# A change to a kernel

A Trainium2 kernel in raw Bass. Each change is traced through the code before it is run; then its result is given, and at the end why.

## The inputs

From the reference program:

~~~python
kernel_name = 'mk_vit_tower_d1_tok_img256_r4_666a66'
~~~

The reference program's inputs, by name, type and shape:

~~~text
x: float32 [8, 64, 56, 56]
L0_tok_W1: float32 [576, 64]
L0_tok_b1: float32 [64]
L0_tok_W2: float32 [64, 576]
L0_tok_b2: float32 [576]
L0_tok_W3: float32 [576, 64]
L0_tok_b3: float32 [64]
L0_attn_nu_log: float32 [128]
L0_attn_theta_log: float32 [128]
L0_attn_gamma_log: float32 [128]
L0_attn_B_re: float32 [128, 64]
L0_attn_B_im: float32 [128, 64]
L0_attn_C_re: float32 [64, 128]
L0_attn_C_im: float32 [64, 128]
L0_attn_D: float32 [64, 64]
L0_ffn_Wr: float32 [64, 8]
L0_ffn_br: float32 [8]
L0_ffn_W1: float32 [8, 64, 64]
L0_ffn_b1: float32 [8, 64]
L0_ffn_g1: float32 [8, 64]
L0_ffn_be1: float32 [8, 64]
L0_ffn_m1: float32 [8, 64]
L0_ffn_v1: float32 [8, 64]
L0_ffn_W2: float32 [8, 64, 64]
L0_ffn_b2: float32 [8, 64]
L0_ffn_g2: float32 [8, 64]
L0_ffn_be2: float32 [8, 64]
L0_ffn_m2: float32 [8, 64]
L0_ffn_v2: float32 [8, 64]
L0_ffn_Wo: float32 [8, 64, 64]
L0_ffn_bo: float32 [8, 64]
~~~

## The kernel

This version passes the check below. Parts that the changes do not touch are left out, as marked.

~~~python
from contextlib import ExitStack
import concourse.bass as bass
from concourse import mybir
F32 = mybir.dt.float32
F32R = mybir.dt.float32r
I32 = mybir.dt.int32
ALU = mybir.AluOpType
ACT = mybir.ActivationFunctionType
AX_X = mybir.AxisListType.X
NB, C, HH, WW = 8, 64, 56, 56
PAIRS = HH // 2
TOK = NB * WW
TAPS = 9
NS = 128
T = 4
J = WW // T
BJ = NB * J
CH = 2 * J
# ... lines 19 to 23 left out
LAST = 5
# ... lines 25 to 39 left out
CONST_AT = {"ident": (128, 0, 128), "emask": (32, 128, 8), "ehalf": (32, 136, 128),
            "pmask": (32, 264, 2), "dup8": (8, 266, 32)}
# ... lines 42 to 47 stand in the diff
    bank, back, i = g_bank(parity, idx), 0, idx - 1
    while back < 3:
        while i >= 0:
            kind, k = G_TILES[i]
            if g_bank((parity + back) % 2, i) == bank and valid(it - back - LAG[kind]):
                return kind, k, it - back - LAG[kind]
# ... lines 54 to 56 left out
def drive(eng, body, before=None):
    for it in range(FULL):
        if before and it in before:
            before[it]()
        body(it, it % 2)
# ... lines 62 to 68 stand in the diff
        eng.wait_ge(sem, per * step + (per if n is None else n))
def middle(ap, axis, n):
# ... lines 71 to 74 left out
def build(nc, d, out):
    with ExitStack() as ctx:
        def sb(name, shape, dt=F32):
            return ctx.enter_context(nc.sbuf_tensor(name, shape, dt))
        def sem(name):
# ... lines 80 to 85 stand in the diff
            return consts[0:rows, at:at + columns]
        ident, emask, ehalf, pmask, dup8 = (constant(n) for n in CONST_AT)
        ehalf_r = sb("ehalf_r", [32, 128], F32R)
        w_conv = sb("w_conv", [128, 4, 128])
        w_convC = sb("w_convC", [128, 2, C])
# ... lines 91 to 93 left out
        w2raw = sb("w2raw", [128, C * TAPS])
# ... lines 95 to 100 left out
        w_mixA = sb("w_mixA", [128, 8, C])
        w_mixB = sb("w_mixB", [128, 128])
        b3col = sb("b3col", [128, 1])
        logs = sb("logs", [128, 3])
# ... lines 105 to 116 left out
        g_in = sb("g_in", [128, T, 2, 128])
        w_in_hi = sb("w_in_hi", [128, 2, T, NS], F32R)
        w_in_lo = sb("w_in_lo", [128, 2, T, NS], F32R)
        c_raw = sb("c_raw", [C, 2, NS])
        d_raw = sb("d_raw", [C, 2, C])
        ct = sb("ct", [128, 3, C])
        w_st = sb("w_st", [128, 2, T, C])
        w_lag = sb("w_lag", [128, T, C])
# ... lines 125 to 148 left out
        xa = sb("xa", [128, 2, NB, WW + 2])
        xb = sb("xb", [128, 2, NB, WW])
        xc = sb("xc", [128, 2, 2, NB, WW])
        xa_hi = sb("xa_hi", [128, NB, WW + 2], F32R)
# ... lines 153 to 155 left out
        gate = sb("gate", [128, 4, TOK])
# ... lines 157 to 177 left out
        lsub = sb("lsub", [WW, 16])
        lexp = sb("lexp", [WW, 16])
# ... lines 180 to 189 left out
        z1_hi = sb("z1_hi", [128, 4, TOK], F32R)
        z1_lo = sb("z1_lo", [128, 4, TOK], F32R)
# ... lines 192 to 202 stand in the diff
        x_in = [sem("x_in0"), sem("x_in1")]
        stored = [sem("stored0"), sem("stored1")]
        (conv_done, h1_ready, s_done, gate_ready, gated_ready, mix_part, h_ready,
         ft_done, sq_ready, ssum_ready, var_ready, rstd_ready, xnt_ready, bt_done, xn_ready,
         u_done, m_ready, uin_ready, carry_a, carry_b, carry_ready, z_ready, n_ready, st_ready, y_done, h2_ready,
         fsum_ready, rt_done, lmax_ready, lsub_ready, lexp_ready, lsum_ready, lrec_ready, wtok_ready, wt_done, wmask_ready,
         wts_ready, wb_done, wbs_ready, l1_done, z1_ready, l2_done, z2_ready, l3_part, fin_ready,
         ot_done, out_ready) = [sem(n) for n in (
# ... lines 211 to 213 left out
             "h2_ready", "fsum_ready", "rt_done", "lmax_ready", "lsub_ready", "lexp_ready", "lsum_ready", "lrec_ready", "wtok_ready",
# ... lines 215 to 230 left out
        w1v = d["L0_tok_W1"].rearrange("(c ki kj) n -> c ki kj n", ki=3, kj=3)
        w3v = d["L0_tok_W3"].rearrange("(c ki kj) n -> c ki kj n", ki=3, kj=3)
        halves = (slice(0, 64), slice(64, 128))
        other = (halves[1], halves[0])
        def gate_input(k, r):
# ... lines 236 to 242 stand in the diff
        def x_arrived(eng, s, q):
            eng.wait_ge(x_in[q], 64 * s + (128 - 64 * q))
        @block.sync
        def _(sp):
            def load_x(s, q):
                if not valid(s):
                    return
                if not (isinstance(s, int) and s < 2):
                    after(sp, conv_done, s - 2)
                    after(sp, gated_ready, s - 2, 9)
                below = xz_view() if isinstance(s, int) and s == PAIRS - 1 else x_rows[0][s + 1]
                above = xz_view() if isinstance(s, int) and s == 0 else x_rows[1][s - 1]
                for half in range(2):
                    sp.dma_start(xa[halves[half], q, :, 1:WW + 1], x_rows[half][s]).then_inc(x_in[q], 16)
                    sp.dma_start(xb[halves[half], q, :, 0:WW - 1], (below, above)[half][:, :, 1:WW]).then_inc(x_in[q], 16)
                for par, row in ((0, above), (1, below)):
                    sp.dma_start(xc[0:64, par, q, :, 1:WW], row[:, :, 0:WW - 1]).then_inc(x_in[q], 16)
                    sp.dma_start(xc[64:128, par, q], row).then_inc(x_in[q], 16)
            def xz_view():
# ... lines 262 to 268 stand in the diff
                ld("ssm", c_raw[:, k, :], d[f"L0_attn_C_{n}"])
                ld("ssm", b_raw[:, k], twice(d[f"L0_attn_B_{n}"], 1))
            ld("ssm", d_raw[:], twice(d["L0_attn_D"], 1))
            for w, src in (("conv", w1v), ("mix", w3v)):
                for half, col, ki in ((0, 0, 1), (0, 1, 0), (1, 0, 2), (1, 1, 1)):
                    if w == "conv":
# ... lines 275 to 285 stand in the diff
            for k, n in enumerate(("b1", "m1", "be1", "b2", "m2", "be2", "g1", "g2", "v1", "v2")):
                ld("ffn", praw[NQ * k:NQ * k + NQ, :], d[f"L0_ffn_{n}"].rearrange("(q e) h -> q (e h)", e=2))
            for hf in halves:
                ld("ffn", w_l1[hf, :].rearrange("p (e h) -> p e h", e=NE), d["L0_ffn_W1"].rearrange("e d h -> d e h"))
            ld("ffn", wr_raw[:], twice(d["L0_ffn_Wr"]))
            w2v = d["L0_ffn_W2"].rearrange("(q e) h k -> e h q k", e=2)
            for e in range(2):
                ld("ffn", w_l2[halves[e], :, halves[e]], w2v[e])
            ld("ffn", w_l3[:], d["L0_ffn_Wo"].rearrange("(q e) h k -> (e h) q k", e=2))
            ld("ffn", bo_raw[:], d["L0_ffn_bo"])
            ld("ffn", br_row[:], twice(d["L0_ffn_br"].rearrange("(o e) -> o e", o=1), 1))
            def store(s, q):
                if valid(s):
                    after(sp, out_ready, s)
                    for par in range(2):
                        sp.dma_start(o_rows[par][s], ostage[:, q, par, :]).then_inc(stored[q], 16)
            def body_io(it, q):
                s = it + 1
                if not isinstance(s, int) or s >= 2:
                    load_x(s, (q + 1) % 2)
                store(it - 5, (q + 1) % 2)
            for it in range(FULL):
                body_io(it, it % 2)
# ... lines 309 to 315 stand in the diff
        @block.gpsimd
        def _(pool):
            fills = [(xa[:, :, :, 0:1], 0.0), (xa[:, :, :, WW + 1:WW + 2], 0.0), (xb[:, :, :, WW - 1:WW], 0.0),
                     (xc[0:64, :, :, :, 0:1], 0.0), (w_conv[0:64, 3, 0:64], 0.0), (w_conv[64:128, 3, 64:128], 0.0),
                     (w_mixB[0:64, 0:64], 0.0), (w_mixB[64:128, 64:128], 0.0), (w_gateB[0:64, 0:64], 0.0),
# ... lines 321 to 324 left out
            for k, (tile, value) in enumerate(fills):
                nc.gpsimd.memset(tile, value).then_inc(pads_zeroed, 1)
                pool.wait_ge(pads_zeroed, k + 1)
# ... lines 328 to 338 stand in the diff
                nc.gpsimd.tensor_tensor(acol[:].rearrange("p a q -> p (a q)"),
                                        acol[:].rearrange("p a q -> p (a q)"), bnhalf[:], ALU.pow).then_inc(bnpow_ready, 1)
            def body(it, q):
                c, b, y, dd = it, it - 2, it - 3, it - 4
# ... lines 343 to 346 left out
                if valid(c):
                    after(pool, x_split, c)
                    nc.gpsimd.tensor_tensor(xa_lo[:], xa[:, q], xa_hi[:].bitcast(F32), ALU.subtract).then_inc(xlo_ready, 1)
# ... lines 350 to 360 left out
                def low_hidden(k):
                    if valid(dd):
                        after(pool, z1_ready, dd, 8, k + 1)
                        nc.gpsimd.tensor_tensor(z1_lo[:, k % 4, :], z1[:, k % 4, :], z1_hi[:, k % 4, :].bitcast(F32),
                                                ALU.subtract).then_inc(z1lo_ready, 1)
                if valid(b):
# ... lines 367 to 369 left out
                    nc.gpsimd.tensor_tensor(u[:, NB:, 1:], m_cos[:, NB:], m_sin[:, 0:NB], ALU.subtract).then_inc(uin_ready, 1)
                for k in range(SPLIT_FROM, 8):
                    low_hidden(k)
                if valid(b):
                    after(pool, n_ready, b, 2)
                    after(pool, y_done, b - 1)
                    nc.gpsimd.tensor_tensor(xst[:, 0:NB], n_cos[:, 0:NB], n_sin[:, NB:], ALU.subtract).then_inc(st_ready, 1)
# ... lines 377 to 379 left out
        def _(act):
            act.dma_start(consts[:], d["consts"]).then_inc(consts_in, 16)
            act.dma_start(w2raw[:], twice(d["L0_tok_W2"])).then_inc(gate_in, 16)
            act.dma_start(b2raw[:], twice(d["L0_tok_b2"].rearrange("(c k) -> c k", k=TAPS))).then_inc(gate_in, 16)
            act.dma_start(b1col[:], twice(d["L0_tok_b1"].rearrange("(c k) -> c k", k=1))).then_inc(gate_in, 16)
            act.dma_start(b3col[:], twice(d["L0_tok_b3"].rearrange("(c k) -> c k", k=1))).then_inc(gate_in, 16)
            act.wait_ge(angles_ready, 1)
            nc.scalar.activation(trig[:], ang[:, 3, :], ACT.Sin).then_inc(trig_ready, 1)
            act.wait_ge(pads_zeroed, FILLS)
            act.wait_ge(gate_in, 16 * loads["gate"])
            w2t = w2raw[:].rearrange("p (c ki kj) -> p ki kj c", ki=3, kj=3)
            b2t = b2raw[:].rearrange("p (ki kj) -> p ki kj", ki=3)
            wg = w_gate[:, 0:6].rearrange("p (kj k) n -> p k kj n", k=2)
            b2o = b2col[:, 0:6].rearrange("p (kj k) -> p k kj", k=2)
            for par, col, ki in ((0, 0, 1), (0, 1, 2), (1, 0, 0), (1, 1, 1)):
                nc.scalar.copy(wg[:, par, :, halves[col]], w2t[:, ki])
                nc.scalar.activation(b2o[halves[col], par], b2t[halves[col], ki], ACT.Copy, scale=0.5)
            for par, ki in ((0, 0), (1, 2)):
                for kj in range(2):
                    nc.scalar.copy(w_gate[:, 6 + par, halves[kj]], w2t[:, ki, kj])
                    nc.scalar.activation(b2col[halves[kj], 6 + par:7 + par], b2t[halves[kj], ki, kj:kj + 1], ACT.Copy,
                                         scale=0.5)
                nc.scalar.activation(b2col[other[par], 8:9], b2t[other[par], ki, 2:3], ACT.Copy, scale=0.5)
# ... lines 403 to 409 stand in the diff
                    after(act, hcent_ready[ln], s)
                    after(act, ssum_ready[ln], s - 1)
                    nc.scalar.activation(sq[:, ln, :], hcent[:, ln, :], ACT.Square).then_inc(sq_ready[ln], 1)
            def turned_back(ln, s, q, dst):
                if valid(s):
                    after(act, bt_done[ln], s)
                    for par in range(2):
                        v = bank[B_M][halves[par], 0:TOK].rearrange("p (t g) -> p g t", t=T)
                        nc.scalar.copy(dst[halves[par], q, par, :].rearrange("p (g t) -> p g t", t=T), v)\
                            .then_inc(xhi_ready[ln], 1)
            def body(it, q):
                c, a, b, y, dd, f = it, it - 1, it - 2, it - 3, it - 4, it - 5
                r = (q + 1) % 2
                def tanh(k):
                    if valid(a):
                        after(act, s_done, a, 9, k + 1)
                        after(act, gated_ready, a if k >= 4 else a - 1, 9, k - 3 if k >= 4 else k + 6)
# ... lines 427 to 438 stand in the diff
                        act.wait_ge(stored[r], 32 * (((f - 2) if isinstance(f, int) else f - 2) // 2) + 32) \
                            if isinstance(f, int) else act.wait_ge(stored[r], 16 * (f - 2) + (32 if r == 0 else 16))
                    nc.scalar.copy(ostage[:, r].rearrange("p q (t c) -> p t q c", t=T),
                                   bank[B_FY][0:BJ, :].rearrange("p (t q c) -> p t q c", t=T, q=2)).then_inc(out_ready, 1)
# ... lines 443 to 448 stand in the diff
                    after(act, wb_done, dd)
                    after(act, z2_ready, dd - 1, 8)
                    nc.scalar.copy(wbs[:], bank[B_M][:, 0:TOK].rearrange("p (q x) -> p q x", q=8)).then_inc(wbs_ready, 1)
                    after(act, h2c_ready, dd - 1)
                    nc.scalar.copy(csts[:], bank[B_M][:, TOK:TOK + WW]).then_inc(csts_ready, 1)
# ... lines 454 to 460 left out
                if valid(c):
                    after(act, conv_done, c)
                    after(act, s_done, c - 2, 9)
                    for par in range(2):
                        nc.scalar.activation(h1s[halves[par], q, par, :], bank[B_FY][halves[par], 0:TOK], ACT.Relu,
                                             bias=b1col[halves[par], 0:1]).then_inc(h1hi_ready, 1)
                    nc.scalar.activation(h1[:, q, :], bank[B_FY][:, 0:TOK], ACT.Relu, bias=b1col[:, 0:1]).then_inc(h1_ready, 1)
                if valid(a):
                    after(act, mix_part, a, 9)
                    after(act, h2_ready, a - 2)
                    nc.scalar.activation(h[:, r, :], bank[B_HO][:, 0:TOK], ACT.Identity, bias=b3col[:, 0:1]).then_inc(h_ready, 1)
# ... lines 472 to 483 left out
            drive(act, body, {4: lambda: act.wait_ge(ffn_weights, 1)})
        @block.vector
        def _(dve):
            chain = [0]
            def link(ins):
                chain[0] += 1
                ins.then_inc(dve_chain, 1)
                dve.wait_ge(dve_chain, chain[0])
# ... lines 492 to 507 left out
            dve.wait_ge(logs_in, 16 * loads["logs"])
# ... lines 509 to 515 left out
            V.tensor_scalar(ang[:, 3, :], ang[:, 3, :], 3.1415925, -3.1415925, ALU.min, ALU.max).then_inc(angles_ready, 1)
# ... lines 517 to 519 left out
            dve.wait_ge(ssm_in, 16 * loads["ssm"])
            dve.wait_ge(pads_zeroed, FILLS)
            dve.wait_ge(trig_ready, 1)
            def first_term(at, x, s, w):
                return V.tensor_scalar(powers[:, 0:x.shape[1], at:at + w], x, s[0], None, ALU.mult)
            def second_term(dst, at, x, s, w):
                V.scalar_tensor_tensor(dst[:, 0], x[:, 1], s[2], powers[:, 0, at:at + w], ALU.mult, ALU.add)
                ins = V.scalar_tensor_tensor(dst[:, 1], x[:, 0], s[1], powers[:, 1, at:at + w], ALU.mult, ALU.add)
                if dst.shape[1] == 3:
                    ins = V.scalar_tensor_tensor(dst[:, 2], x[:, 0], s[2], powers[:, 2, at:at + w], ALU.mult, ALU.add)
# ... lines 530 to 545 left out
            for m in range(1, 8):
# ... lines 547 to 554 left out
                link(ins)
# ... lines 556 to 559 left out
                if m >= 3:
                    for c, other_c, si in ((0, 1, s[2]), (1, 0, s[1])):
                        dst = rot[:, c, 1 + n:1 + n + w]
                        ins = V.scalar_tensor_tensor(dst, rot[:, other_c, 1:1 + w], si, dst, ALU.mult, ALU.add)
                if m == 3:
                    V.tensor_copy(rot[:, 0, 0:1], stepper[:, 0, 2:3])
                    ins = V.tensor_copy(rot[:, 1, 0:1], stepper[:, 2, 2:3])
# ... lines 567 to 572 stand in the diff
            for k in range(1, T):
                for c, si in ((0, 2), (1, 1)):
                    ins = V.scalar_tensor_tensor(g_in[:, k, c], g_in[:, 0, 1 - c], lam[:, si, k:k + 1], g_in[:, k, c],
                                                 ALU.mult, ALU.add)
            ins.then_inc(g_ready, 1)
            dve.wait_ge(ct_turned, 1)
            V.tensor_copy(ct[:, 0, :], bank[2][:, 0:C])
            V.tensor_copy(ct[:, 2, :], bank[2][:, C:2 * C])
            V.tensor_scalar(ct[:, 1, :], bank[2][:, C:2 * C], -1.0, None, ALU.mult).then_inc(ct_ready, 1)
            dve.wait_ge(ct_ready, 1)
            for t in range(T):
                ins = V.tensor_scalar(w_st[:, :, t, :], ct[:, 0:2, :], lam[:, 0, t + 1:t + 2], None, ALU.mult)
            link(ins)
            for t in range(T):
# ... lines 587 to 602 stand in the diff
                link(V.tensor_copy(pcol[:].rearrange("p a q -> p (a q)"), bank[B_M][:, 0:40]))
                V.tensor_scalar(acol[:], pcol[:, 8:10], BN_EPS, None, ALU.add).then_inc(bnvar_ready, 1)
            def batch_norm_factors():
                dve.wait_ge(bnpow_ready, 1)
                link(V.tensor_tensor(acol[:], acol[:], pcol[:, 6:8], ALU.mult))
                dve.wait_ge(consts_in, 16 * loads["consts"])
                for k in range(2 * NQ):
                    V.tensor_scalar(adiag[:, k, :], ident, acol[:, k // NQ, k % NQ:k % NQ + 1], None, ALU.mult)
                pv = pcol[:, 0:6].rearrange("p (l v) q -> p v l q", v=3)
                link(V.tensor_tensor(pv[:, 0], pv[:, 0], pv[:, 1], ALU.subtract))
                link(V.tensor_tensor(pv[:, 0], pv[:, 0], acol[:], ALU.mult))
                link(V.tensor_tensor(pv[:, 0], pv[:, 0], pv[:, 2], ALU.add))
                V.tensor_copy(c1col[:], pcol[:, 0])
                V.tensor_scalar(nc2col[:], pcol[:, 3], -1.0, None, ALU.mult)
                for e, hf in enumerate(halves):
                    for qq in range(NQ):
                        dst = c2m[hf, qq, :].rearrange("p (r e) -> p r e", r=4)[:, :, 2 * qq + e:2 * qq + e + 1]
                        V.tensor_copy(dst, middle(pcol[hf, 3, qq:qq + 1], 1, 4))
                for k, hf in enumerate(halves):
                    V.tensor_scalar(w_rt[hf, NE * k:NE * k + NE], wr_raw[hf, :], 1.0 / NB, None, ALU.mult)
                V.tensor_copy(ehalf_r[:], ehalf).then_inc(adiag_ready, 1)
            def expert_factors():
                dve.wait_ge(cst_made, 1)
                for k, hf in enumerate(halves):
                    V.tensor_scalar(w_cst[:, hf], bank[B_HO][0:32, 0:C], pmask[:, k:k + 1], None, ALU.mult)
# ... lines 628 to 630 left out
                link(V.tensor_tensor(w_l1[:], w_l1[:], bank[B_M][:], ALU.mult))
            def expert_split():
                V.tensor_copy(w_l2_hi[:], w_l2[:])
# ... lines 634 to 640 stand in the diff
                    after(dve, ft_done[ln], s)
                    V.tensor_reduce(hsum[:, ln, :], ht, AX_X, ALU.add).then_inc(hsum_ready[ln], 1)
                    after(dve, hsum_ready[ln], s)
                    V.scalar_tensor_tensor(hcent[:, ln, :].rearrange("p (g c) -> p g c", c=C), middle(hsum[:, ln, :], 2, C),
                                           -1.0 / C, ht, ALU.mult, ALU.add).then_inc(hcent_ready[ln], 1)
            def channel_sums(ln, s):
                if valid(s):
                    after(dve, sq_ready[ln], s)
                    V.tensor_reduce(ssum[:, ln, :], sq[:, ln, :].rearrange("p (g c) -> p g c", c=C), AX_X, ALU.add)\
                        .then_inc(ssum_ready[ln], 1)
            def variance(ln, s):
                if valid(s):
                    after(dve, ssum_ready[ln], s)
                    after(dve, rstd_ready[ln], s - 1)
                    V.tensor_scalar(varr[:, ln, :], ssum[:, ln, :], 1.0 / C, LN_EPS, ALU.mult, ALU.add)\
                        .then_inc(var_ready[ln], 1)
# ... lines 657 to 663 left out
            def body(it, q):
                c, a, b, y, dd, f = it, it - 1, it - 2, it - 3, it - 4, it - 5
                r = (q + 1) % 2
                def gating(k):
                    if valid(a):
                        after(dve, gate_ready, a, 9, k + 1)
                        after(dve, mix_part, a if k >= 4 else a - 1, 9, k - 3 if k >= 4 else k + 6)
                        V.scalar_tensor_tensor(gated[:, k % 4, :].rearrange("p (b w) -> p b w", b=NB),
                                               gate[:, k % 4, :].rearrange("p (b w) -> p b w", b=NB), 1.0, gate_input(k, r),
                                               ALU.add, ALU.mult).then_inc(gated_ready, 1)
                def low_parts(ln, s, buf, dst):
                    if valid(s):
                        for par in range(2):
# ... lines 677 to 679 left out
                            V.tensor_tensor(lo, v, hi.bitcast(F32), ALU.subtract).then_inc(xn_ready[ln], 1)
                def softmax_max():
                    if valid(dd):
                        lg = bank[B_M][0:WW, 0:16].rearrange("p (r e) -> p r e", r=2)
                        after(dve, rt_done, dd)
                        V.tensor_reduce(lmax[:], lg, AX_X, ALU.max).then_inc(lmax_ready, 1)
                        after(dve, lmax_ready, dd)
                        V.tensor_tensor(lsub[:].rearrange("p (r e) -> p r e", r=2), lg, middle(lmax[:], 2, NE), ALU.subtract)\
                            .then_inc(lsub_ready, 1)
                def softmax_sum():
                    if valid(dd):
                        after(dve, lexp_ready, dd)
                        V.tensor_reduce(lsum[:], lexp[:].rearrange("p (r e) -> p r e", r=2), AX_X, ALU.add)\
                            .then_inc(lsum_ready, 1)
                def softmax_reciprocal():
                    if valid(dd):
                        after(dve, lsum_ready, dd)
                        V.reciprocal(lrec[:], lsum[:]).then_inc(lrec_ready, 1)
                def softmax_weights():
                    if valid(dd):
                        after(dve, lrec_ready, dd)
                        after(dve, wt_done, dd - 1)
                        V.tensor_tensor(wfull[:].rearrange("p (r e) -> p r e", r=2), lexp[:].rearrange("p (r e) -> p r e", r=2),
                                        middle(lrec[:], 2, NE), ALU.mult).then_inc(wfull_ready, 1)
                def weights_high():
                    if valid(dd):
                        after(dve, wfull_ready, dd)
                        V.tensor_copy(wtok[0:WW, 0:16].bitcast(F32R), wfull[:]).then_inc(whi_ready, 1)
                def weights_low():
                    if valid(dd):
                        after(dve, whi_ready, dd)
                        V.tensor_tensor(wtok[0:WW, 16:32], wfull[:], wtok[0:WW, 0:16], ALU.subtract).then_inc(wtok_ready, 1)
                def split_rows():
                    if valid(c):
                        x_arrived(dve, c, q)
                        after(dve, conv_done, c - 1)
                        V.tensor_copy(xa_hi[:], xa[:, q]).then_inc(x_split, 1)
                def spread_weights():
                    if valid(dd):
                        after(dve, wt_done, dd)
                        after(dve, wb_done, dd - 1)
                        V.tensor_tensor(wmask[:], middle(bank[B_M][0:32, 64:64 + WW], 1, 8), middle(emask, 2, WW),
                                        ALU.mult).then_inc(wmask_ready, 1)
                        V.tensor_copy(wts[:], bank[B_M][0:32, 64:64 + WW]).then_inc(wts_ready, 1)
                def second_residual():
                    if valid(y):
                        after(dve, y_done, y)
# ... lines 727 to 748 stand in the diff
                gating(6)
                low_parts(0, b, q, xn1)
                gating(7)
                centre(1, y)
                gating(8)
                channel_sums(1, y)
                variance(1, y)
                normalise(1, y)
                if isinstance(it, int) and it in between:
                    between[it]()
                if valid(c):
                    after(dve, h1_ready, c)
                    for par in range(2):
                        after(dve, h1hi_ready, c, 2, par + 1)
                        V.tensor_tensor(h1s[other[par], q, par, :], h1[halves[par], q, :],
                                        h1s[halves[par], q, par, :].bitcast(F32), ALU.subtract).then_inc(h1s_ready, 1)
# ... lines 765 to 774 left out
                if valid(b):
                    after(dve, uin_ready, b - 1, 2)
                    after(dve, u_done, b)
                    src = bank[B_T][:, 0:4 * BJ].rearrange("p (g c) -> p g c", c=CH)
                    for dst, tr in ((m_cos, 0), (m_sin, 1)):
                        V.tensor_tensor(dst[:], src, middle(rot[:, tr, 1:1 + CH], 1, 2 * NB), ALU.mult).then_inc(m_ready, 1)
# ... lines 781 to 797 left out
                if valid(b):
                    after(dve, z_ready, b)
                    after(dve, st_ready, b - 1, 2)
                    for dst, tr in ((n_cos, 0), (n_sin, 1)):
                        V.tensor_tensor(dst[:], z[:, :, 0:CH], middle(rot[:, tr, 0:CH], 1, 2 * NB), ALU.mult)\
# ... lines 803 to 805 left out
                if valid(y):
                    after(dve, rt_done, y - 1)
                    V.tensor_reduce(fsum[:].rearrange("p (j t) -> p j t", t=T),
                                    bank[B_M][:, 0:TOK].rearrange("p (t b j) -> p j t b", t=T, b=NB), AX_X, ALU.add)\
# ... lines 810 to 812 left out
                if valid(dd):
                    after(dve, l3_part, dd, 8)
# ... lines 815 to 821 stand in the diff
                return nc.tensor.matmul(dst, lhsT, rhs, start=start, stop=stop, skip_group_check=True)
            pe.wait_ge(consts_in, 16 * loads["consts"])
            pe.wait_ge(ssm_in, 16 * loads["ssm"])
# ... lines 825 to 848 stand in the diff
                pe.wait_ge(adiag_ready, 1)
                after(pe, h_ready, 1)
                for qq in range(NQ):
                    mm(bank[B_HO][0:32, 0:C], c2m[:, qq, :], w_l3[:, qq, :], qq == 0, False)
                mm(bank[B_HO][0:32, 0:C], dup8, bo_raw[:], False, True).then_inc(cst_made, 1)
                after(pe, h1_ready, 2)
                mm(bank[B_FY][:], onesq[:], adiag[:, NQ:2 * NQ, :]).then_inc(arow_made, 1)
                after(pe, xn_ready[0], 0, 2)
                mm(bank[B_M][:], onesq[:], adiag[:, 0:NQ, :]).then_inc(arow_made, 1)
            def free_bank(it, q, idx):
                prev = g_previous(it, q, idx)
# ... lines 860 to 863 left out
            def body(it, q):
                c, a, b, y, dd, f = it, it - 1, it - 2, it - 3, it - 4, it - 5
                r = (q + 1) % 2
                def gate_product(k):
                    if not valid(a):
                        return
                    if k == 0:
                        after(pe, h1s_ready, a, 2)
                    o = free_bank(it, q, k)
                    if k < 8:
                        mm(o, w_gate_hi[:, k, :], h1s[:, r, k % 2, :], True, False)
                        ins = mm(o, w_gate_lo[:, k, :], h1s[:, r, k % 2, :], False, True)
                    else:
                        ins = mm(o, w_gateB[:], h1[:, r, :])
                    ins.then_inc(s_done, 1)
                def mix_product(k):
                    if not valid(a):
                        return
                    after(pe, gated_ready, a, 9, k + 1)
                    if k < 8:
                        ins = mm(bank[B_HO][halves[k % 2], 0:TOK], w_mixA[:, k, :], gated[:, k % 4, :], k < 2, False)
                    else:
                        ins = mm(bank[B_HO][:, 0:TOK], w_mixB[:], gated[:, k % 4, :], False, True)
                    ins.then_inc(mix_part, 1)
# ... lines 888 to 901 left out
                def logits():
                    if valid(dd):
                        after(pe, fsum_ready, dd)
                        mm(bank[B_M][0:WW, 0:16], fsum[:], w_rt[:], True, False)
                        mm(bank[B_M][0:WW, 0:16], ones_row[:, 0:WW], br_row[:].rearrange("p r e -> p (r e)"), False, True)\
                            .then_inc(rt_done, 1)
# ... lines 908 to 935 left out
                def weights_turn():
                    if valid(dd):
                        after(pe, wtok_ready, dd)
                        nc.tensor.transpose(bank[B_M][0:32, 64:192], wtok[:], ident).then_inc(wt_done, 1)
                def weights_spread():
                    if valid(dd):
                        after(pe, wmask_ready, dd)
                        after(pe, wts_ready, dd)
                        mm(bank[B_M][:, 0:TOK], ehalf_r[:], wmask[:].rearrange("p q x -> p (q x)"))
                        mm(bank[B_M][:, TOK:TOK + WW], w_cst[:], wts[:]).then_inc(wb_done, 1)
                def conv_taps():
                    if valid(c):
                        x_arrived(pe, c, q)
# ... lines 949 to 951 left out
                        for k in range(3):
                            hi, lo = (v[:, :, k:k + WW] for v in (xa_hi, xa_lo))
# ... lines 954 to 965 stand in the diff
                    after(pe, h_ready, b)
                    after(pe, m_ready, b - 1, 2)
                    turn(0, b, lambda t: h[:, q, t::T])
# ... lines 969 to 987 stand in the diff
                if valid(y):
                    after(pe, h2_ready, y)
                    after(pe, hcent_ready[0], b) if valid(b) else after(pe, m_ready, b - 1, 2)
# ... lines 991 to 999 stand in the diff
                        o = free_bank(it, q, G_TILES.index(("l1", k)))
# ... lines 1001 to 1003 left out
                        mm(o, w_l1_hi[:, ws], xn2[:, q, k % 2, :], True, False)
                        mm(o, w_l1_lo[:, ws], xn2[:, q, k % 2, :], False, True).then_inc(l1_done, 1)
                def l2(k):
                    if valid(dd):
                        o = free_bank(it, q, G_TILES.index(("l2", k)))
                        if k < SPLIT_FROM:
                            after(pe, z1_ready, dd, 8, k + 1)
                            mm(o, w_l2[:, k // 2, :], z1[:, k % 4, :]).then_inc(l2_done, 1)
                            return
                        after(pe, z1lo_ready, dd, 8 - SPLIT_FROM, k - SPLIT_FROM + 1)
                        mm(o, w_l2_hi[:, k // 2, :], z1_hi[:, k % 4, :], True, False)
                        mm(o, w_l2_lo[:, k // 2, :], z1_hi[:, k % 4, :], False, False)
                        mm(o, w_l2_hi[:, k // 2, :], z1_lo[:, k % 4, :], False, True).then_inc(l2_done, 1)
# ... lines 1017 to 1025 left out
                if valid(b):
# ... lines 1027 to 1029 left out
                    for cc in range(2):
                        o = bank[B_T][:, 2 * BJ * cc:2 * BJ * cc + 2 * BJ].rearrange("p (b r j) -> p b r j", b=NB, r=2)
                        for t in range(T):
                            mm(o, w_in_hi[:, cc, t, :], xn[:, t], t == 0, False)
                            ins = mm(o, w_in_lo[:, cc, t, :], xn[:, t], False, t == T - 1)
                    ins.then_inc(u_done, 1)
                l1(2)
                for k in range(8):
# ... lines 1038 to 1043 left out
                    if k == TURN_BACK_AT:
                        after(pe, xn_ready[0], b, 2) if valid(b) else after(pe, csts_ready, dd)
# ... lines 1046 to 1052 stand in the diff
        "L0_ffn_g1", "L0_ffn_be1", "L0_ffn_m1", "L0_ffn_v1", "L0_ffn_W2", "L0_ffn_b2", "L0_ffn_g2",
        "L0_ffn_be2", "L0_ffn_m2", "L0_ffn_v2", "L0_ffn_Wo", "L0_ffn_bo"]
def constants(np):
    k, m = np.arange(32) % 16, np.arange(128)
    values = {
        "ident": np.eye(128),
        "emask": (k[:, None] // NE == np.arange(8)[None, :] % 2) & (k[:, None] % NE // 2 == np.arange(8)[None, :] // 2),
        "ehalf": k[:, None] % 2 == m[None, :] // C,
# ... lines 1061 to 1083 left out
~~~

## The check

Each version is built for the chip and then run in the instruction-level simulator with its race detector on. The run must end, and the outputs must be finite and agree with the reference within bounds. A version can fail by a data race, a semaphore race, a deadlock, NaN or inf, wrong values, a read of memory that it has not written, or a refusal by the build. The simulator fills memory that was never written with NaN and refuses most reads of bytes that still belong to an earlier tile.

## Change 1, to the kernel above

~~~diff
--- before.py
+++ after.py
@@ -42,6 +42,8 @@
 CONST_COLUMNS = 298
 def valid(step):
     return not isinstance(step, int) or 0 <= step < PAIRS
+def first_router(it):
+    return isinstance(it, int) and it == 4
 def g_bank(parity, idx):
     return (NG * parity + idx) % GBANKS
 def g_previous(it, parity, idx):
@@ -62,7 +64,7 @@
     with eng.Fori(0, (PAIRS - FULL) // 2) as i:
         for k in range(2):
             body(2 * i + (FULL + k), (FULL + k) % 2)
-    for it in range(PAIRS, PAIRS + LAST + 1):
+    for it in range(PAIRS, PAIRS + LAST):
         body(it, it % 2)
 def after(eng, sem, step, per=1, n=None):
     if valid(step):
@@ -80,6 +82,7 @@
             return ctx.enter_context(nc.semaphore(name))
         bank = [ctx.enter_context(nc.psum_tensor(f"bank{i}", [128, 512], F32)) for i in range(8)]
         B_HO, B_FY, B_T, B_M = 4, 5, 6, 7
+        G_TURNED = (B_T, B_M)
         consts = sb("consts", [128, CONST_COLUMNS])
         def constant(name):
             rows, at, columns = CONST_AT[name]
@@ -192,11 +195,11 @@
         z2 = sb("z2", [128, 4, TOK])
         fin = sb("fin", [128, TOK])
         ostage = sb("ostage", [BJ, 2, 2, T * C])
-        (consts_in, tok_in, ssm_in, ffn_in, logs_in, gate_in, pads_zeroed, gate_assembled, tok_high, tok_weights, exps_ready, angles_ready, trig_ready, g_ready,
+        (consts_in, conv_in, mix_in, ssm_in, ffn_in, logs_in, gate_in, pads_zeroed, gate_assembled, tok_high, tok_weights, exps_ready, angles_ready, trig_ready, g_ready,
          win_turned, ct_turned, ct_ready, lag_made, ssm_weights, bnvar_ready, bnpow_ready,
          pcol_made, adiag_ready, arow_made, c2m_ready, cst_made, ffn_weights, dve_chain, x_split, xlo_ready,
          h1hi_ready, h1s_ready, wfull_ready, whi_ready, csts_ready, h2c_ready) = [sem(n) for n in (
-             "consts_in", "tok_in", "ssm_in", "ffn_in", "logs_in", "gate_in", "pads_zeroed", "gate_assembled", "tok_high", "tok_weights", "exps_ready", "angles_ready", "trig_ready",
+             "consts_in", "conv_in", "mix_in", "ssm_in", "ffn_in", "logs_in", "gate_in", "pads_zeroed", "gate_assembled", "tok_high", "tok_weights", "exps_ready", "angles_ready", "trig_ready",
              "g_ready", "win_turned", "ct_turned", "ct_ready", "lag_made", "ssm_weights",
              "bnvar_ready", "bnpow_ready", "pcol_made", "adiag_ready", "arow_made", "c2m_ready", "cst_made", "ffn_weights", "dve_chain",
              "x_split", "xlo_ready", "h1hi_ready", "h1s_ready", "wfull_ready", "whi_ready", "csts_ready", "h2c_ready")]
@@ -236,7 +239,7 @@
             if k < 6:
                 return xa[:, r, :, k // 2:k // 2 + WW]
             return xc[:, k - 6, r] if k < 8 else xb[:, r]
-        loads = {"consts": 1, "gate": 4, "tok": 0, "logs": 3, "ssm": 0, "ffn": 0}
+        loads = {"consts": 1, "gate": 4, "conv": 0, "mix": 0, "logs": 3, "ssm": 0, "ffn": 0}
         def twice(src, axis=0):
             return middle(src, axis, 2)
         block = ctx.enter_context(nc.Block())
@@ -262,7 +265,7 @@
                 return d["zeros"].rearrange("c (b w) -> c b w", b=NB)
             def ld(group, dst, src):
                 loads[group] += 1
-                sp.dma_start(dst, src).then_inc({"tok": tok_in, "ssm": ssm_in, "ffn": ffn_in}[group], 16)
+                sp.dma_start(dst, src).then_inc({"conv": conv_in, "mix": mix_in, "ssm": ssm_in, "ffn": ffn_in}[group], 16)
             for k, n in enumerate(("nu_log", "theta_log", "gamma_log")):
                 sp.dma_start(logs[:, k:k + 1], d[f"L0_attn_{n}"].rearrange("(c k) -> c k", k=1)).then_inc(logs_in, 16)
             for k, n in enumerate(("re", "im")):
@@ -275,11 +278,11 @@
                         dst = w_conv[halves[half], 0:3, halves[col]]
                     else:
                         dst = w_mixA[:, 0:6].rearrange("p (kj k) n -> p k kj n", k=2)[halves[half], col]
-                    ld("tok", dst, src[:, ki])
+                    ld(w, dst, src[:, ki])
                 for par, ki in ((0, 0), (1, 2)):
-                    ld("tok", w_convC[:, par] if w == "conv" else w_mixA[:, 6 + par],
+                    ld(w, w_convC[:, par] if w == "conv" else w_mixA[:, 6 + par],
                        src[:, ki, 0:2].rearrange("c kj n -> kj c n"))
-                    ld("tok", (w_conv[:, 3] if w == "conv" else w_mixB)[other[par], halves[par]], src[:, ki, 2])
+                    ld(w, (w_conv[:, 3] if w == "conv" else w_mixB)[other[par], halves[par]], src[:, ki, 2])
                 if w == "conv":
                     load_x(0, 0)
             load_x(1, 1)
@@ -309,7 +312,7 @@
             with sp.Fori(0, (PAIRS - FULL) // 2 - 1) as i:
                 for k in range(2):
                     body_io(2 * i + (FULL + k), (FULL + k) % 2)
-            for it in range(PAIRS - 2, PAIRS + LAST + 1):
+            for it in range(PAIRS - 2, PAIRS + LAST):
                 body_io(it, it % 2)
             for q in range(2):
                 sp.wait_ge(stored[q], 16 * PAIRS)
@@ -328,11 +331,11 @@
             pool.wait_ge(tok_high, 1)
             nc.gpsimd.tensor_tensor(w_gate_lo[:], w_gate[:], w_gate_hi[:].bitcast(F32), ALU.subtract)\
                 .then_inc(tok_weights, 1)
-            pool.wait_ge(tok_in, 16 * loads["tok"])
-            nc.gpsimd.tensor_scalar(w_mixB[:], w_mixB[:], 0.5, None, ALU.mult).then_inc(tok_weights, 1)
             pool.wait_ge(tok_high, 2)
             nc.gpsimd.tensor_tensor(w_conv_lo[:], w_conv[:, 0:3], w_conv_hi[:].bitcast(F32), ALU.subtract)\
                 .then_inc(tok_weights, 1)
+            pool.wait_ge(mix_in, 16 * loads["mix"])
+            nc.gpsimd.tensor_scalar(w_mixB[:], w_mixB[:], 0.5, None, ALU.mult).then_inc(tok_weights, 1)
             nc.gpsimd.tensor_scalar(w_mixA[:], w_mixA[:], 0.5, None, ALU.mult).then_inc(tok_weights, 1)
             def batch_norms():
                 pool.wait_ge(bnvar_ready, 1)
@@ -403,7 +406,7 @@
                 nc.scalar.copy(w_gateB[halves[par], other[par]], w2t[halves[par], ki, 2]).then_inc(gate_assembled, 1)
             act.wait_ge(gate_assembled, 2)
             nc.scalar.copy(w_gate_hi[:], w_gate[:]).then_inc(tok_high, 1)
-            act.wait_ge(tok_in, 16 * loads["tok"])
+            act.wait_ge(conv_in, 16 * loads["conv"])
             nc.scalar.copy(w_conv_hi[:], w_conv[:, 0:3]).then_inc(tok_high, 1)
             def square(ln, s, q):
                 if valid(s):
@@ -427,12 +430,15 @@
                         g = bank[g_bank(q, k)][:, 0:TOK]
                         nc.scalar.activation(gate[:, k % 4, :], g, ACT.Tanh, bias=b2col[:, k:k + 1], scale=0.5)\
                             .then_inc(gate_ready, 1)
+                def softmax_exp():
+                    if valid(dd):
+                        after(act, lsub_ready, dd)
+                        after(act, lsum_ready, dd - 1)
+                        nc.scalar.activation(lexp[:], lsub[:], ACT.Exp).then_inc(lexp_ready, 1)
                 tanh(0)
                 tanh(1)
-                if valid(dd):
-                    after(act, lsub_ready, dd)
-                    after(act, lsum_ready, dd - 1)
-                    nc.scalar.activation(lexp[:], lsub[:], ACT.Exp).then_inc(lexp_ready, 1)
+                if not first_router(it):
+                    softmax_exp()
                 if valid(f):
                     after(act, ot_done, f)
                     if valid(f - 2):
@@ -443,6 +449,8 @@
                 tanh(2)
                 tanh(3)
                 square(0, b, q)
+                if first_router(it):
+                    softmax_exp()
                 tanh(4)
                 tanh(5)
                 if valid(dd):
@@ -567,6 +575,8 @@
                 link(ins)
             turn_r, turn_i, nturn_i = rot[:, 0, CH + 1:CH + 2], rot[:, 1, CH + 1:CH + 2], nturn[:]
             V.tensor_scalar(nturn_i, turn_i, -1.0, None, ALU.mult)
+            x_arrived(dve, 0, 0)
+            V.tensor_copy(xa_hi[:], xa[:, 0]).then_inc(x_split, 1)
             for k in range(1, T):
                 ins = V.tensor_scalar(g_in[:, k], g_in[:, 0], lam[:, 0, k:k + 1], None, ALU.mult)
             link(ins)
@@ -587,16 +597,20 @@
                 for cc, x in ((0, 2), (1, 0)):
                     V.scalar_tensor_tensor(w_st[:, cc, t, :], ct[:, x, :], lam[:, 2, t + 1:t + 2], w_st[:, cc, t, :],
                                            ALU.mult, ALU.add)
-            dve.wait_ge(win_turned, 2)
-            turned = [bank[k // 2][:, 256 * (k % 2):256 * (k % 2) + 256].rearrange("p (c n) -> p c n", c=2)
-                      for k in range(T)]
-            for k in range(T):
-                ins = V.tensor_copy(w_in_hi[:, :, T - 1 - k], turned[k])
-            link(ins)
-            for k in range(T):
-                V.tensor_tensor(w_in_lo[:, :, T - 1 - k], turned[k], w_in_hi[:, :, T - 1 - k].bitcast(F32), ALU.subtract)
-            dve.wait_ge(lag_made, 1)
-            V.tensor_copy(w_lag[:], bank[3][:, 0:T * C].rearrange("p (k c) -> p k c", k=T)).then_inc(ssm_weights, 1)
+            def lag_weights():
+                dve.wait_ge(lag_made, 1)
+                V.tensor_copy(w_lag[:], bank[3][:, 0:T * C].rearrange("p (k c) -> p k c", k=T))
+            def chunk_input_weights():
+                dve.wait_ge(win_turned, 2)
+                turned = [bank[G_TURNED[k // 2]][:, 256 * (k % 2):256 * (k % 2) + 256].rearrange("p (c n) -> p c n", c=2)
+                          for k in range(T)]
+                for k in range(T):
+                    ins = V.tensor_copy(w_in_hi[:, :, T - 1 - k], turned[k])
+                link(ins)
+                for k in range(T):
+                    ins = V.tensor_tensor(w_in_lo[:, :, T - 1 - k], turned[k], w_in_hi[:, :, T - 1 - k].bitcast(F32),
+                                          ALU.subtract)
+                ins.then_inc(ssm_weights, 1)
             def batch_norm_columns():
                 dve.wait_ge(ffn_in, 16 * loads["ffn"])
                 dve.wait_ge(pcol_made, 1)
@@ -634,7 +648,7 @@
                 link(V.tensor_copy(w_l1_hi[:], w_l1[:]))
                 V.tensor_tensor(w_l2_lo[:], w_l2[:], w_l2_hi[:].bitcast(F32), ALU.subtract)
                 V.tensor_tensor(w_l1_lo[:], w_l1[:], w_l1_hi[:].bitcast(F32), ALU.subtract).then_inc(ffn_weights, 1)
-            between = {2: batch_norm_factors, 3: expert_split}
+            between = {1: chunk_input_weights, 2: batch_norm_factors, 3: expert_split}
             def centre(ln, s):
                 if valid(s):
                     ht = bank[B_T][0:BJ, :].rearrange("p (g c) -> p g c", c=C)
@@ -727,22 +741,37 @@
                         after(dve, h2c_ready, y - 2)
                         after(dve, ft_done[1], y - 2)
                         V.tensor_tensor(h2[:, r, :], bank[B_FY][:, 0:TOK], h[:, r, :], ALU.add).then_inc(h2_ready, 1)
-                softmax_max()
-                gating(0)
-                gating(1)
-                softmax_sum()
-                gating(2)
-                softmax_reciprocal()
-                centre(0, b)
-                softmax_weights()
-                gating(3)
-                weights_high()
-                channel_sums(0, b)
-                weights_low()
-                variance(0, b)
+                if first_router(it):
+                    for k in range(3):
+                        gating(k)
+                    centre(0, b)
+                    gating(3)
+                    channel_sums(0, b)
+                    softmax_max()
+                    variance(0, b)
+                    softmax_sum()
+                    softmax_reciprocal()
+                    softmax_weights()
+                    weights_high()
+                    weights_low()
+                else:
+                    softmax_max()
+                    gating(0)
+                    gating(1)
+                    softmax_sum()
+                    gating(2)
+                    softmax_reciprocal()
+                    centre(0, b)
+                    softmax_weights()
+                    gating(3)
+                    weights_high()
+                    channel_sums(0, b)
+                    weights_low()
+                    variance(0, b)
                 gating(4)
                 spread_weights()
-                split_rows()
+                if not (isinstance(it, int) and it == 0):
+                    split_rows()
                 gating(5)
                 normalise(0, b)
                 second_residual()
@@ -815,7 +844,7 @@
                     after(dve, ot_done, dd - 1)
                     after(dve, h2c_ready, dd)
                     V.tensor_tensor(fin[:], bank[B_HO][:, 0:TOK], h2c[:], ALU.add).then_inc(fin_ready, 1)
-            drive(dve, body, {2: batch_norm_columns, 3: expert_factors})
+            drive(dve, body, {1: lag_weights, 2: batch_norm_columns, 3: expert_factors})
         @block.tensor
         def _(pe):
             def mm(dst, lhsT, rhs, start=True, stop=True):
@@ -825,24 +854,26 @@
             for c in range(2):
                 ins = nc.tensor.transpose(bank[2][:, C * c:C * c + C], c_raw[:, c, :], ident[0:C, 0:C])
             ins.then_inc(ct_turned, 1)
-            pe.wait_ge(g_ready, 1)
-            for k in range(T):
-                for c in range(2):
-                    o = (2 * (k % 2) + c) * 128
-                    ins = nc.tensor.transpose(bank[k // 2][:, o:o + 128], g_in[:, k, c, :], ident)
-                if k % 2:
-                    ins.then_inc(win_turned, 1)
-            pe.wait_ge(ct_ready, 1)
-            for k in range(T):
-                o = bank[3][:, C * k:C * k + C]
-                mm(o, g_in[:, k, 0, :], ct[:, 0, :], True, False)
-                ins = mm(o, g_in[:, k, 1, :], ct[:, 1, :], False, k > 0)
-                if k == 0:
-                    ins = mm(o, d_raw[:].rearrange("p a c -> p (a c)"), ident[0:C, 0:C], False, True)
-            ins.then_inc(lag_made, 1)
-            pe.wait_ge(tok_weights, 4)
-            pe.wait_ge(ssm_weights, 1)
+            pe.wait_ge(tok_weights, 2)
+            def recurrence_weights():
+                pe.wait_ge(g_ready, 1)
+                pe.wait_ge(ct_ready, 1)
+                for k in range(T):
+                    o = bank[3][:, C * k:C * k + C]
+                    mm(o, g_in[:, k, 0, :], ct[:, 0, :], True, False)
+                    ins = mm(o, g_in[:, k, 1, :], ct[:, 1, :], False, k > 0)
+                    if k == 0:
+                        ins = mm(o, d_raw[:].rearrange("p a c -> p (a c)"), ident[0:C, 0:C], False, True)
+                ins.then_inc(lag_made, 1)
+                for k in range(T):
+                    for c in range(2):
+                        o = (2 * (k % 2) + c) * 128
+                        ins = nc.tensor.transpose(bank[G_TURNED[k // 2]][:, o:o + 128], g_in[:, k, c, :], ident)
+                    if k % 2:
+                        ins.then_inc(win_turned, 1)
+                pe.wait_ge(tok_weights, 4)
             def batch_norm_columns():
+                pe.wait_ge(ssm_weights, 1)
                 pe.wait_ge(ffn_in, 16 * loads["ffn"])
                 nc.tensor.transpose(bank[B_M][:, 0:40], praw[:], ident[0:40, 0:40]).then_inc(pcol_made, 1)
             def expert_factors():
@@ -954,12 +985,14 @@
                             mm(o, w_conv_hi[:, k, :], hi, k == 0, False)
                             mm(o, w_conv_hi[:, k, :], lo, False, False)
                             mm(o, w_conv_lo[:, k, :], hi, False, False)
-                def conv_outer():
-                    if valid(c):
+                def conv_outer(part):
+                    if valid(c) and part == 0:
                         for par in range(2):
                             mm(bank[B_FY][halves[par], 0:TOK], w_convC[:, par, :], xc[:, par, q], False, False)
+                    if valid(c) and part == 1:
                         mm(bank[B_FY][:, 0:TOK], w_conv[:, 3, :], xb[:, q], False, True).then_inc(conv_done, 1)
-                logits()
+                if not first_router(it):
+                    logits()
                 gate_product(0)
                 gate_product(1)
                 if valid(b):
@@ -969,19 +1002,21 @@
                 output_turn()
                 gate_product(2)
                 gate_product(3)
+                gate_product(4)
+                if first_router(it):
+                    logits()
                 mix_product(0)
                 mix_product(1)
-                gate_product(4)
                 own_tokens()
                 mix_product(2)
                 mix_product(3)
                 gate_product(5)
                 weights_turn()
                 states_to_output()
+                mix_product(4)
+                mix_product(5)
                 weights_spread()
                 gate_product(6)
-                mix_product(4)
-                mix_product(5)
                 after(pe, csts_ready, dd)
                 turn_back(0, b)
                 gate_product(7)
@@ -991,9 +1026,10 @@
                     turn(1, y, lambda t: h2[:, r, t::T])
                 gate_product(8)
                 conv_taps()
+                conv_outer(0)
                 mix_product(6)
                 mix_product(7)
-                conv_outer()
+                conv_outer(1)
                 mix_product(8)
                 def l1(k):
                     if valid(dd):
@@ -1046,7 +1082,7 @@
                         turn_back(1, y)
                 l3(6)
                 l3(7)
-            drive(pe, body, {2: batch_norm_columns, 3: expert_factors, 4: lambda: pe.wait_ge(ffn_weights, 1)})
+            drive(pe, body, {1: recurrence_weights, 2: batch_norm_columns, 3: expert_factors, 4: lambda: pe.wait_ge(ffn_weights, 1)})
 _INS = ["x", "L0_tok_W1", "L0_tok_b1", "L0_tok_W2", "L0_tok_b2", "L0_tok_W3", "L0_tok_b3",
         "L0_attn_nu_log", "L0_attn_theta_log", "L0_attn_gamma_log", "L0_attn_B_re", "L0_attn_B_im",
         "L0_attn_C_re", "L0_attn_C_im", "L0_attn_D", "L0_ffn_Wr", "L0_ffn_br", "L0_ffn_W1", "L0_ffn_b1",
~~~

### Trace

1. Hunks in order.
- `first_router(it)`: true at it 4 only.
- `drive` and the store loop end at `PAIRS + LAST` instead of `+ 1`.
- `G_TURNED = (B_T, B_M)`: banks 6 and 7.
- `tok_in` splits into `conv_in` and `mix_in`; loads, dict and `ld` follow.
- Pool: `w_conv_lo` goes before the `w_mixB` scaling.
- Act waits `conv_in`; the softmax Exp moves at it 4.
- DVE: the split of row 0 moves to the prelude; `lag_weights` runs before it 1, `chunk_input_weights` inside it 1; the softmax is reordered at it 4.
- PE: waits `tok_weights` 2; `recurrence_weights` runs before it 1; the `ssm_weights` wait moves to it 2; `gate_product(4)`, `logits`, the mix products and `conv_outer` are reordered.

2. Does the shorter loop lose a last step? LAST = 5 and PAIRS = 28, so the final it is 32. `f = it - 5` gives 27 and `store(it - 5, ...)` gives 27, the last pair. At it 33 every step is 28 or more and invalid. Stores still reach 16*28 = 448 on each `stored[q]`. Nothing is lost.

3. Do the split load counts hold? For each w, `ld` runs 4 times and then 2*2 times, so conv = 8 and mix = 8, wait values 128. The sync block is written first, so `loads` is complete when Act and Pool read it. `tok_weights` rises in Pool order: gate_lo 1, conv_lo 2, mixB 3, mixA 4. Pool runs one queue; each core does its share in order and an instruction completes when all eight are done, so 2 means gate_lo and conv_lo. PE at it 0 reads `w_convC` and `w_conv[:, 3]` directly: `tok_weights` 2 follows `tok_high` 2, which follows Act's `conv_in` wait. `w_mixA` and `w_mixB` are first read at it 1, after PE's wait for 4. Those bytes are covered.

4. Is the early split of row 0 ordered? `x_arrived(dve, 0, 0)` waits for 128; a load makes eight increments of 16, which is 128. The pads of `xa` are covered by DVE's earlier `pads_zeroed` wait. `x_split` becomes 1 there, and it 0 skips `split_rows`, so c = 1 makes it 2. `load_x(0, 0)` waits for nothing, so no cycle arises. Closed.

5. Do banks 6 and 7 clash with the main work? PE transposes into them before body 1; DVE reads them in `between[1]`. PE's users of B_T and B_M at it 1 are steps b, y or dd, all negative. At it 2 `batch_norm_columns` begins with `pe.wait_ge(ssm_weights, 1)`, incremented by the last `w_in_lo` subtraction. `w_lag` was written earlier on the same DVE queue, so its readers are ordered too. That move holds.

6. Bank 3 is the other scratch. `recurrence_weights` writes `bank[3][:, C * k:C * k + C]` and increments `lag_made`; DVE's `lag_weights` waits for it and reads `bank[3][:, 0:T * C]`, all 256 columns. Before the change PE could not enter its loop until `ssm_weights` 1, which followed that copy. Now which wait stops PE from reusing bank 3 at it 1?
PE order after `lag_made`: eight transposes into banks 6 and 7, `pe.wait_ge(tok_weights, 4)`, body(1). `tok_weights` comes from Pool, whose waits shown for it (`tok_high`, `mix_in`) do not involve the lag copy. In body 1, a = 0: `gate_product(0)` waits `after(pe, h1s_ready, a, 2)`. DVE makes those two increments in body(0), before `lag_weights` is called. So this wait does not cover the copy either.

7. Do the gate tiles use bank 3? `o = free_bank(it, q, k)` uses `g_bank`, `(NG * parity + idx) % GBANKS`. The value of GBANKS is left out; banks 4 to 7 have names of their own, and banks 0 to 3 were only prelude scratch, which points to GBANKS = 4. PE issues gate products 0, 1, 2, 3 and 4 before `mix_product(0)`, and any four consecutive indices cover all four banks, so one of k = 0 to 3 lands in bank 3. With nine gate, eight l1 and eight l2 tiles, NG would be 25 and k = 2 would give (25 + 2) % 4 = 3.

8. Could `free_bank` close it? Its body is partly left out, but it starts from `g_previous(it, q, idx)`, which only finds gate, l1 or l2 tiles of valid steps. At it 1 the first use of each bank has no predecessor: back = 0 has no same-bank index among those before it, and back = 1 gives step -1 or lower. No tile stands for the lag scratch. Act's tanh 0 to 3 waits on `s_done` and an invalid step -1, so it does not involve DVE. The first PE wait that follows the copy is `mix_product(0)` on `gated_ready`, after the bank 3 write has been issued. Under the Trainium skill's page on PSUM, a TensorE write and a VectorE read in the same bank and quadrant must be separated by a semaphore; the chip does not arbitrate. Here DVE's read of `w_lag` and PE's gate write to bank 3 have nothing between them, and the gate write can also replace the lag values with `start=True`.

9. Is there a cycle in the reordering at it 4? dd = 0. `logits` follows `gate_product(4)`, which needs only tanh(0). DVE does gating 0 to 3, `centre`, `channel_sums`, then `softmax_max`. Act does tanh 0 to 3, `square`, then Exp, in the matching order. `softmax_sum` waits for `lexp_ready`, which needs only `lsub`. Then `weights_turn` waits for `wtok_ready`. No cycle appears.

10. In a steady trip, `mix_product(4)` and `(5)` now precede `weights_spread`. Gating(5) needs tanh(5), which Act issues before its `wb_done` wait, and DVE's `spread_weights` needs only `wt_done`, issued earlier. `conv_outer(0)` continues the accumulation in B_FY while mix writes B_HO, a different bank. Both hold.

11. Weighing: loads, row split, banks 6 and 7, tail and softmax order close. The bank 3 reuse at it 1 is unordered on every schedule, since no wait chain joins the two accesses; the doubt left is the unprinted GBANKS and the rest of `free_bank`. The forecast is that the race detector reports PE's gate tile against DVE's lag copy before any value check.

Verdict before the run: it fails with a data race (chance of passing: 14 in 100).

### Result

The version failed with a data race.

~~~text
PsumBankConflict: PSUM bank conflict (core 0): PE WRITE(bank3) and the earlier DVE READ(bank3) both use PSUM bank 3, partitions 0-31, and nothing orders them: the earlier instruction is DVE instruction #130 and engine PE is only synchronized with DVE instructions through #129.
Prior Instruction I-1706 : DVE TensorCopy wait:S[lag_made]>=1 out=[dt.float32@w_lag_set:[[256, 128], [1, 256]]] in=[dt.float32@bank3_set:[[512, 128], [1, 256]]] 
Current Instruction I-3030 :  PE Matmult out=[dt.float32@bank3_set:[[512, 128], [1, 448]]] in=[dt.float32r@h1s_set:[[1792, 128], [1, 448]], dt.float32r@w_gate_hi_set+256:[[1024, 128], [1, 128]]] start_tensor_calc=True stop_tensor_calc=False tile_size=(128, 128) tile_position=(0, 0) 
~~~

## Trying a fix

Steps 6 to 8 found it. DVE #130 (I-1706) is the `w_lag` copy; PE I-3030, at `w_gate_hi` offset 256 = 2*128, is `gate_product(2)`. A repair must count that copy, stop PE before body(1), and raise the later `ssm_weights` target to 2.

~~~diff
--- before.py
+++ after.py
@@ -600,5 +600,5 @@
             def lag_weights():
                 dve.wait_ge(lag_made, 1)
-                V.tensor_copy(w_lag[:], bank[3][:, 0:T * C].rearrange("p (k c) -> p k c", k=T))
+                V.tensor_copy(w_lag[:], bank[3][:, 0:T * C].rearrange("p (k c) -> p k c", k=T)).then_inc(ssm_weights, 1)
             def chunk_input_weights():
                 dve.wait_ge(win_turned, 2)
@@ -873,6 +873,7 @@
                         ins.then_inc(win_turned, 1)
                 pe.wait_ge(tok_weights, 4)
+                pe.wait_ge(ssm_weights, 1)
             def batch_norm_columns():
-                pe.wait_ge(ssm_weights, 1)
+                pe.wait_ge(ssm_weights, 2)
                 pe.wait_ge(ffn_in, 16 * loads["ffn"])
                 nc.tensor.transpose(bank[B_M][:, 0:40], praw[:], ident[0:40, 0:40]).then_inc(pcol_made, 1)
~~~

PE enters body(1) only after the lag copy, so every bank 3 gate tile follows it. DVE makes increment 1 in `lag_weights` and increment 2 in `chunk_input_weights`, in queue order, so step 2 still waits for `w_in_lo`. `lag_made` is issued before PE's new wait and DVE's body(0) needs nothing from PE's body(1), so no cycle forms. The main doubt is a second fault behind the race, perhaps in left-out lines or the reordering at it 4. Chance of passing: 85 in 100.

The patched version passed the check.

The run confirms that the added order clears the reported conflict and that no second fault shows in the check; the patched version was not run on a chip. The patch cures the fault. It gives up overlap of the copy with `gate_product(0)` and `(1)` at it 1. "A repair must count that copy, stop PE before body(1)" is false: a wait just before `gate_product(2)`, or scratch in `B_HO`, whose `mix_product(0)` waits on `gated_ready`, would also order it.

## Why change 1 failed

The rule, from the Trainium skill's PSUM page and the message: accesses by two engines to one bank and quadrant need a semaphore order. Before the change, the PE prelude ended with `pe.wait_ge(ssm_weights, 1)`, incremented by the lag copy itself.

A chip can be harmed: the page reports `PSUM_COLLISION` and wrong data on overlap, and an early gate write would replace the lag values. Whether they overlap in time was not run.

The trace in hindsight. The forecast of the trace was right, by the right cause. Steps 6 to 8 decided it.

Small false words:
- Step 8, "DVE's read of `w_lag`": the copy reads bank 3 and writes `w_lag`.
- Step 9, "DVE does gating 0 to 3, `centre`": `gating(3)` follows `centre(0, b)`.
- Step 10, "needs only `wt_done`": `spread_weights` also waits on `after(dve, wb_done, dd - 1)`; no cycle results.

Steps 7 and 8 rested on left-out lines: GBANKS, the tile counts behind NG = 25, and the rest of `free_bank`. The message confirms that k = 2 used bank 3 and that no wait covered the copy. The patched version's pass supports the other closings in simulation.

To carry over. When setup work moves from a prelude into a pipelined loop, list the PSUM banks it uses as scratch. Check that the next access by another engine to the same bank and quadrant is ordered after the scratch's last use. A wait at that access, or earlier in its queue, that counts a semaphore increment on that use or on a later compute instruction of the same engine gives this order.
